# A change to a kernel

A Trainium2 kernel in raw Bass. Each change is traced through the code before it is run; then its result is given, and at the end why.

## The inputs

From the reference program:

~~~python
kernel_name = 'mk_prb_d1_jaxref_r8_c63ea5'
~~~

The reference program's inputs, by name, type and shape:

~~~text
L0_attn_x: float32 [4, 1024, 128]
L0_attn_W_attn: float32 [128, 384]
L0_attn_b_attn: float32 [384]
L0_attn_W_proj: float32 [128, 128]
L0_attn_b_proj: float32 [128]
L0_attn_score_gain: float32 []
L0_ffn_gate_w: float32 [128, 8]
L0_ffn_gate_b: float32 [8]
L0_ffn_w1: float32 [8, 128, 256]
L0_ffn_b1: float32 [8, 256]
L0_ffn_w2: float32 [8, 128, 256]
L0_ffn_b2: float32 [8, 256]
L0_ffn_wg: float32 [8, 256, 256]
L0_ffn_bg: float32 [8, 256]
L0_ffn_w3: float32 [8, 256, 128]
L0_ffn_b3: float32 [8, 128]
~~~

## The kernel

This version passes the check below. Parts that the changes do not touch are left out, as marked.

~~~python
from contextlib import ExitStack
import concourse.bass as bass
from concourse import mybir
F32 = mybir.dt.float32
BF16 = mybir.dt.bfloat16
I32 = mybir.dt.int32
ALU = mybir.AluOpType
ACT = mybir.ActivationFunctionType
AX = mybir.AxisListType.X
P = 128
LN_EPS = 1e-5
SMALL = 1e-6
HUGE = 1e30
TINY = 1e-37
HALF = 512
TERMS = ((0, 3, 0), (3, 5, 1), (5, 6, 2))
NK = 6
VW = 10
SUM_R, SUM_U = 8, 9
def wait(engine, semaphore, value):
    if isinstance(value, int) and value <= 0:
        return
    engine.wait_ge(semaphore, value)
def layer_kernel(nc, x, w_attn, b_attn, w_proj, b_proj, score_gain, gate_w, gate_b, w_expert, out):
    B, T, C = x.shape
    E, _, WW = w_expert.shape
    F = 2 * P
    H = 16
    D = C // H
    N = B * T
    NT = N // P
    TB = T // P
    assert C == P and D == 8 and F == 2 * P
    TOPK = 2
    R = 2 * P
    NX = (N * TOPK + E * (R - 1)) // R
    XW = C + 2
    IN_W1, IN_W2, IN_WG, IN_W3 = 0, F, 2 * F, 4 * F
    IN_B1, IN_B2, IN_BG, IN_B3 = 4 * F + 2 * C, 4 * F + 2 * C + 2, 4 * F + 2 * C + 4, 4 * F + 2 * C + 6
    assert WW == IN_B3 + C
    NQ = B * H // 4
# ... lines 42 to 54 stand in the diff
        for n in range(TB - 1):
            k, w = P * (n + 1), T - P * (n + 1)
            if w < HALF:
                short.append((g, n, k, w, n))
# ... lines 59 to 62 left out
        while short:
            a = short.pop(0)
            fits = [b for b in short if a[3] + b[3] == HALF]
            short.remove(fits[0])
            BY_HEAD[g].append([a, fits[0]])
# ... lines 68 to 115 stand in the diff
        def sb(name, shape, dt=F32):
            return ctx.enter_context(nc.sbuf_tensor(name, shape, dt))
        def sem(name):
            return ctx.enter_context(nc.semaphore(name))
        def dram(name, shape, dt=F32):
            return nc.dram_tensor(name, shape, dt, kind="Internal").ap()
# ... lines 122 to 127 left out
        ys_d = dram("weighted_y", [N * TOPK + NYB * R, C])
        ident = sb("ident", [P, P])
        tri = sb("earlier", [P, P])
        ones = sb("ones", [P, P])
        causal = sb("causal", [P, P])
        usel = sb("usel", [P, VW])
# ... lines 134 to 142 left out
        sel = sb("sel", [P, TB, C])
        bgate = sb("bgate", [P, E])
        bp = sb("bp", [P, C])
        gain = sb("gain", [P, 1])
        gsign = sb("gsign", [P, 4])
# ... lines 148 to 154 stand in the diff
        te = sb("te", [P, NX + 1], I32)
        gate_v = sb("gate_v", [P, 1])
        msum = sb("msum", [P, NQ, 4, MCOLS])
        weights = ExitStack()
# ... lines 159 to 168 stand in the diff
        qkf = x_t[:, :, :].rearrange("p n c -> p (n c)").rearrange("p (a s t) -> p a s t", a=2, s=2)
        early = weights.enter_context(ExitStack())
        xnb = [early.enter_context(nc.sbuf_tensor(f"xnb{i}", [P, TB, C], F32)) for i in range(2)]
        xnT = [early.enter_context(nc.sbuf_tensor(f"xnT{i}", [P, T], F32)) for i in range(2)]
        vb = [early.enter_context(nc.sbuf_tensor(f"vb{i}", [P, 4, TB, 4, VW], F32)) for i in range(2)]
        xnT_all = early.enter_context(nc.sbuf_tensor("xnT_all", [P, B, T], F32))
        early.close()
        parts = [weights.enter_context(nc.sbuf_tensor(f"parts{b}", [P, 2, 3, T], BF16)) for b in (0, 2)]
        weights.enter_context(nc.sbuf_tensor("rest_of_vb", [P, 2 * (TB * C + T + 4 * TB * 4 * VW) - 6 * T], F32))
# ... lines 178 to 186 stand in the diff
        w_in, w_ffn = sem("small_weights_in"), [sem(f"expert_in{i}") for i in range(NWB)]
        x_in, w_late = [sem("x_in0"), sem("x_in1")], sem("late_weights_in")
        xn_ready = [sem("xn_ready_vec"), sem("xn_ready_pool")]
        s_gain = sem("gain_sign")
        ln_v, ln_s = sem("ln_vector"), sem("ln_sqrt")
        xnb_ready, tr_done, xnT_ready = sem("xnb_ready"), sem("xn_transposed"), sem("xnT_ready")
# ... lines 193 to 196 left out
        part_a, part_b = sem("part_rounded"), sem("second_part_rounded_vec")
        part_v, part_p = [[sem(f"{n}_{e}") for e in ("pool", "vec")] for n in ("part_rest", "last_part_rounded")]
        part_out = [sem(f"parts_stored{b}") for b in range(B)]
        v_out = [sem("v_stored0"), sem("v_stored1")]
        route, r_mm, r_exp = sem("route"), sem("route_mm"), sem("route_exp")
# ... lines 202 to 223 stand in the diff
        phase = ExitStack()
        def tmp(name, shape, dt=F32):
            return phase.enter_context(nc.sbuf_tensor(name, shape, dt))
        st = tmp("st", [P, TB, 6])
# ... lines 228 to 232 left out
        rt = [tmp(f"rt{i}", [P, NT, E]) for i in range(6)]
        rs = tmp("rs", [P, 12, NT])
        rx = tmp("rx", [P, NX + 1, E])
        rxs = tmp("rxs", [P, NX + 1])
# ... lines 237 to 251 stand in the diff
        junk = {e: [tmp(f"junk_{e}{i}", [P, HALF], BF16) for i in range(2)] for e in "VA"}
        QS = [tmp(f"QS{i}", [P, 2, T], BF16) for i in range(2)]
        KS = [tmp(f"KS{i}", [P, 2, T], BF16) for i in range(2)]
        in_rows = [slice(64 * r, 64 * r + NK * D) for r in range(2)]
        VS = [tmp(f"VS{i}", [P, TB, 4, VW]) for i in range(2)]
# ... lines 257 to 262 left out
        VG = C + E
# ... lines 264 to 271 left out
        bank_of = lambda *who: bank[PLACE[who] % NBANK // 2][:, PLACE[who] % NBANK % 2, :]
        score = lambda n: bank_of("score", n)
        piece = lambda m: bank_of("piece", m)
        acc = bank[3][:, 1, :]
# ... lines 276 to 286 left out
        def wait_bank(engine, *who):
            if PLACE[who] >= NBANK:
                engine.wait_ge(*last_read(takers[PLACE[who] - NBANK]))
# ... lines 290 to 318 left out
        def _(sp):
# ... lines 320 to 365 left out
                sp.wait_ge(part_out[b], 96)
            def load_expert(i):
                if i % 3 == 0:
# ... lines 369 to 398 stand in the diff
                    wait(sp, fin_v, 7 * b)
                    wait(sp, proj, CH * b)
# ... lines 401 to 416 stand in the diff
                            tiles = slice(b * TB, (b + 1) * TB)
                            sp.dma_start(gat[:, k, tiles, :], y_v[:, k, tiles, :]).then_inc(gathered[b], 16)
            for par in range(2):
                sp.wait_ge(s_out[par], 32 * (NQ // 2 - 1) + par)
                sp.wait_ge(y_out[par], 64 * (NQ // 2 - 1) + par)
# ... lines 422 to 450 left out
        def _(pool):
# ... lines 452 to 488 left out
            def scatter(k, t):
                if t == 0:
                    wait(pool, xs_out, 16 * k * NT)
                    pool.iota(xn_row[:, :, C], [[P, NT]], base=k * N, channel_multiplier=1,
                              allow_small_or_imprecise_dtypes=True).then_inc(row_end, 1)
                    pool.tensor_copy(xn_row[:, :, C + 1], prob[:, :, k]).then_inc(row_end, 1)
                    pool.wait_ge(row_end, 2 * k + 2)
                pool.indirect_dma_start(xs_d, bass.IndirectOffsetOnAxis(pos[:, k, t:t + 1], 0),
                                        xn_row[:, t, :], None).then_inc(xs_out, 16)
            def x_and_bias(b):
                pool.wait_ge(x_again, 16)
                pool.wait_ge(w_late, 48)
                some = xr[:, b * TB:(b + 1) * TB, :]
                pool.tensor_tensor(some, some, bp[:, :].unsqueeze(1).to_broadcast([P, TB, C]), ALU.add).then_inc(res_x, 1)
            def times_scale(b):
# ... lines 504 to 554 stand in the diff
        @block.scalar
        def _(act):
            act.dma_start(wa[:, 0:3 * C], w_attn).then_inc(w_in, 16)
# ... lines 558 to 584 left out
            for b, n in rounds:
# ... lines 586 to 600 left out
                for s in (1, 0):
                    if n == 0:
                        act.wait_ge(qk_f, 2 * b + 4 - s)
                    else:
# ... lines 605 to 666 stand in the diff
            pe.wait_ge(w_in, 16 * 5)
            with pe.Fori(0, B // 2) as i:
                for par in range(2):
                    pe.wait_ge(xnb_ready, i * 2 + par + 1)
                    pe.wait_ge(v_ev, i * 2 + par + 1)
                    for t in range(TB):
                        last = pe.transpose(flat[par][:, t * P:(t + 1) * P], xnb[par][:, t, :], ident[:, :])
# ... lines 674 to 698 left out
            m_all = rt[4][:, :, :].rearrange("p t e -> p (t e)")
            pe.matmul(bank[1][:, 0, 0:NT * E], tri[:, :], m_all, start=True, stop=True).then_inc(r_mm, 1)
# ... lines 701 to 780 stand in the diff
                                at = (c * (TB // CH) + t) * P
# ... lines 782 to 803 stand in the diff
            for c in range(CH):
                for n in range(c * TB // CH, (c + 1) * TB // CH):
                    last = pe.matmul(flat[1][:, n * P:(n + 1) * P], sel[:, n, :], fw[:, 0, :], start=True, stop=True)
                last.then_inc(rb_mm, 1)
            for c in range(CH):
                pe.wait_ge(yn_ready, NE + c + 1)
                for n in range(c * TB // CH, (c + 1) * TB // CH):
                    last = pe.matmul(flat[2][:, n * C:(n + 1) * C], yT[:, n * P:(n + 1) * P], wp[:, :], start=True, stop=True)
                last.then_inc(proj, 1)
        @block.vector
        def _(vec):
# ... lines 815 to 950 left out
            vec.wait_ge(s_gain, 2)
            vec.reciprocal(gsign[:, 2:3], gsign[:, 1:2]).then_inc(s_gain, 1)
# ... lines 953 to 973 stand in the diff
                vec.tensor_scalar(fw[:, 2, :], fw[:, 1, :], 2.0 / T, SMALL, ALU.mult, ALU.add).then_inc(fin_v, 1)
                vec.wait_ge(fin_v, at + 2)
                vec.scalar_tensor_tensor(fw[:, 1, :], fw[:, 2, :], gsign[:, 3:4], fw[:, 2, :], ALU.mult, ALU.mult).then_inc(fin_v, 1)
                vec.wait_ge(fin_v, at + 3)
                vec.tensor_tensor(fw[:, 2, :], fw[:, 1, :], fw[:, 1, :], ALU.mult).then_inc(fin_v, 1)
# ... lines 979 to 984 left out
            def experts_in(b, k):
                vec.wait_ge(gathered[b], 16 * TOPK)
# ... lines 987 to 1018 stand in the diff
                        vec.tensor_tensor(some, bank_of("proj", CH * b + c).rearrange("p (t c) -> p t c", c=C), some,
                                          ALU.add).then_inc(res_y, 1)
            piece_sums(vec, NE, mrow)
            vec.wait_ge(res_x, B)
            for k in range(TOPK):
                for b in range(B_POOL, B):
                    experts_in(b, k)
            vec.wait_ge(sums_in, 16 * (2 * NE + 2 + 4))
            vec.wait_ge(ms_t, B)
            vec.wait_ge(sc_out, 16 * NE)
# ... lines 1029 to 1041 left out
def expert_rows(np, w1, b1, w2, b2, wg, bg, w3, b3):
    E, C, F = w1.shape
# ... lines 1044 to 1065 left out
~~~

## The check

Each version is built for the chip and then run in the instruction-level simulator with its race detector on. The run must end, and the outputs must be finite and agree with the reference within bounds. A version can fail by a data race, a semaphore race, a deadlock, NaN or inf, wrong values, a read of memory that it has not written, or a refusal by the build. The simulator fills memory that was never written with NaN and refuses most reads of bytes that still belong to an earlier tile. The race detector takes semaphore waits and drains, with what follows from them, as order. Queue order serves between TensorE's matmuls and transposes, except in the row-tile case below; on another engine it does not order a compute instruction's write after an earlier compute instruction's read, whatever the distance. It also counts as data races, when nothing orders them, two engines on one PSUM bank and 32-partition quadrant, reads included; two matmuls from different row tiles of one tiling mode into one bank and quadrant; and two Pool instructions in which different Q7 cores both read or both write the same 16 partitions, the cores being counted from each operand's start partition. A wait on an engine's compute instruction covers its earlier compute instructions. Most reads of SBUF or PSUM bytes last written under another tensor's name are refused, padding included.

## Change 1, to the kernel above

~~~diff
--- before.py
+++ after.py
@@ -42,13 +42,13 @@
     CH = T // HALF
     STEPS = [(c, j) for c in range(CH) for j in range(TB) if P * j < HALF * (c + 1)]
     NS = len(STEPS)
-    NH = 2 * NS
     LOW = [max(0, P * j - HALF * c) for c, j in STEPS]
     DIAG = [P * j >= HALF * c for c, j in STEPS]
-    ALL = NQ * NH
+    ENDS = [max(k for k in range(NS) if STEPS[k][0] == c) for c in range(CH)]
+    ALL = NQ * NS
     MASKS = [0]
-    for s in range(ALL):
-        MASKS.append(MASKS[-1] + DIAG[s % NH // 2])
+    for n in range(ALL):
+        MASKS.append(MASKS[-1] + DIAG[n % NS])
     BY_HEAD, MCOLS = [[] for _ in range(4)], TB - 1
     for g in range(4):
         short = []
@@ -68,48 +68,47 @@
     PIECES = [piece for p in range(2) for pair in zip(BY_HEAD[2 * p], BY_HEAD[2 * p + 1]) for piece in pair]
     MCOLS += (TB - 1) // 2
     NP = len(PIECES)
-    ENDS = [max(k for k in range(NS) if STEPS[k][0] == c) for c in range(CH)]
-    LAST = [2 * max(k for k in range(NS) if STEPS[k][0] == c) + 1 for c in range(CH)]
-    PLAN = ["A", "V", "VA", "VA", "V", "VA", "VA", "VA", "", "V", "", "", "V", "", "", "",
-            "V", "VA", "V", "VA", "VA", "VA", "V", "VA"]
+    PLAN = ["VA", "VAV", "VAV", "VAVA", "V", "V", "V", "V", "VA", "VAV", "VAV", "VAVA"]
     EARLY = 3
-    plan = lambda q, h: PLAN[h].replace("A", "V") if q < EARLY else PLAN[h]
+    plan = lambda n: PLAN[n % NS].replace("A", "V") if n < EARLY * NS else PLAN[n % NS]
     PIECE_AT, PIECE_COUNT = [[] for _ in range(ALL)], [{"V": 0, "A": 0}]
-    for s in range(ALL):
-        for e in plan(s // NH, s % NH):
-            PIECE_AT[s].append((len(PIECE_COUNT) - 1, e))
+    for n in range(ALL):
+        for e in plan(n):
+            PIECE_AT[n].append((len(PIECE_COUNT) - 1, e))
             PIECE_COUNT.append({k: v + (k == e) for k, v in PIECE_COUNT[-1].items()})
     assert len(PIECE_COUNT) - 1 == NP * NQ
-    PIECE_ENGINE = [e for of_x in PIECE_AT for _, e in of_x]
-    R_POOL = {1, 3, 5, 7, 8, 10, 12, 14, 15, 19, 21, 23}
-    RLAG, AVLAG = 2, 5
-    NU, NW = 8, 8
+    PIECE_ENGINE = [e for of_n in PIECE_AT for _, e in of_n]
     SCATTERS = TOPK * NT
-    by_pool = lambda y: y >= SCATTERS and y % NH in R_POOL
+    PER_STEP = 2
+    POOL_SQUARES = [(1,), (1,), (1,), (1,), (0,), (0,), (0,), (0, 1), (), (1,), (1,), (1,)]
+    by_pool = lambda n, p: n * PER_STEP >= SCATTERS and p in POOL_SQUARES[n % NS]
+    NU, AVLAG = 4, 2
     NXT, NWB, NYB = 6, 3, 4
-    STAGES = ("tx", "m1", "m2", "ga", "gb", "my")
-    FFN_FROM, FFN_TO, EVAC = SCATTERS + 5, ALL - 22, 1
-    TURNS = [(i, n) for p in range(0, NX, 2) for n in STAGES for i in (p, p + 1) if i < NX]
-    FFN_AT = [[] for _ in range(ALL + 2 * AVLAG)]
-    X_OF = {}
+    NPAIR = -(-NX // 2)
+    tiles_of = lambda p: range(2 * p, min(2 * p + 2, NX))
+    TURNS = []
+    for p in range(NPAIR):
+        TURNS += [("tx", p)] + [("m", i) for i in tiles_of(p)] + [("ga", p), ("gb", p), ("my", p)]
+    FFN_FROM, FFN_TO = SCATTERS // PER_STEP + 3, ALL - 12
+    FFN_AT, STEP_OF = [[] for _ in range(ALL + AVLAG + 2)], {}
     for k, turn in enumerate(TURNS):
-        X_OF[turn] = FFN_FROM + k * (FFN_TO - FFN_FROM) // len(TURNS)
-        FFN_AT[X_OF[turn]].append(turn)
+        STEP_OF[turn] = FFN_FROM + k * (FFN_TO - FFN_FROM) // len(TURNS)
+        FFN_AT[STEP_OF[turn]].append(turn)
     NE = B - 1
-    HEADS_X = 4 * NH
-    SIDE = [HEADS_X * (b + 1) for b in range(NE)]
-    X_BIAS = SCATTERS + 14
-    S_SUMS, S_TURN, S_SCALE, S_MOVE, S_TIMES, S_PROJ = 6, 10, 12, 14, 24, 28
-    side = lambda x, by: [b for b in range(NE) if SIDE[b] + by == x]
+    SIDE = [4 * NS * (b + 1) for b in range(NE)]
+    BIAS_FROM = SCATTERS // PER_STEP + 6
+    S_SUMS, S_TURN, S_SCALE, S_MOVE, S_TIMES, S_PROJ = 3, 5, 6, 7, 12, 14
+    side = lambda n, by: [b for b in range(NE) if SIDE[b] + by == n]
     NBANK = 7
     takers = []
-    for s in range(ALL):
-        takers += [("score", 2 * s + r) for r in range(2)] + [("piece", m) for m, _ in PIECE_AT[s]]
-        takers += [(n, i) for i, n in FFN_AT[s]]
-        takers += [("sums", b) for b in side(s, S_TURN)]
-        takers += [("proj", CH * b + c) for c in range(CH) for b in side(s, S_PROJ + 2 * c)]
+    for n in range(ALL):
+        takers += [("piece", m) for m, _ in PIECE_AT[n]] + [("score", 4 * n + g) for g in range(4)]
+        for kind, i in FFN_AT[n]:
+            takers += [("m1", i), ("m2", i)] if kind == "m" else [(kind, i)]
+        takers += [("sums", b) for b in side(n, S_TURN)]
+        takers += [("proj", CH * b + c) for c in range(CH) for b in side(n, S_PROJ + c)]
     PLACE = {who: k for k, who in enumerate(takers)}
-    NE = B - 1
+    B_POOL = 2
     ROUTE_M, ROUTE_PLACES, ROUTE_STEPS = 12, 29, 32
     ctx = ExitStack()
     with ctx:
@@ -148,7 +147,7 @@
         xn_row = sb("xn_row", [P, NT, XW])
         xn = xn_row[:, :, 0:C]
         xt_all = sb("xt_all", [P, 2 * NXT, XW])
-        row_to = [sb(f"row_to{i}", [P, 2], I32) for i in range(NYB)]
+        row_to = [sb(f"row_to{i}", [P, 4], I32) for i in range(2)]
         logit = sb("logit", [P, NT, E])
         prob = sb("prob", [P, NT, 2])
         pos = sb("pos", [P, 2, NT], I32)
@@ -159,10 +158,10 @@
         def late(name, shape, dt=F32):
             return weights.enter_context(nc.sbuf_tensor(name, shape, dt))
         wb = [late(f"wb{i}", [P, WW]) for i in range(NWB)]
-        xT = [late(f"xT{i}", [P, R]) for i in range(2)]
+        xT = [late(f"xT{i}", [P, 2, R]) for i in range(2)]
         x1 = [late(f"x1_{i}", [P, 2, R]) for i in range(2)]
-        zT = [late(f"zT{i}", [P, 2, R]) for i in range(2)]
-        sT = [late(f"sT{i}", [P, 2, R]) for i in range(2)]
+        zT = [late(f"zT{i}", [P, 2, 2, R]) for i in range(2)]
+        sT = [late(f"sT{i}", [P, 2, 2, R]) for i in range(2)]
         weights.close()
         xr = xn
         x_t = weights.enter_context(nc.sbuf_tensor("x_t", [P, NT, C], F32))
@@ -178,9 +177,11 @@
         parts.append(weights.enter_context(nc.sbuf_tensor("parts3", [P, 2, 3, T], BF16)))
         weights.close()
         gat = sb("gat", [P, 2, NT, C])
+        pad = NWB * WW + 2 * (2 * R + 2 * R + 4 * R + 4 * R) - 2 * NT * C
+        sb("rest_of_ffn", [P, pad])
         mrow, sums, fw = sb("mrow", [P, 1, H, TB]), sb("sums", [P, 2, P]), sb("fw", [P, 3, P])
         yT, scale = sb("yT", [P, T]), sb("scale", [P, T])
-        sb("rest_of_early", [P, 2 * (TB * C + T + 4 * TB * 4 * VW) + B * T - NT * C - 6 * P - 2 * T])
+        sb("rest_of_early", [P, 2 * (TB * C + T + 4 * TB * 4 * VW) + B * T - NT * C - 6 * P - 2 * T - pad])
         xt = [xt_all[:, 2 * i:2 * i + 2, :] for i in range(NXT)]
         bank = [ctx.enter_context(nc.psum_tensor(f"bank{i}", [P, 2, HALF], F32)) for i in range(4)]
         c_pool, c_vec = sem("constants_pool"), sem("constants_vec")
@@ -202,22 +203,21 @@
         z_out, row_end, xs_out = sem("xs_emptied"), sem("row_ends"), sem("xs_scattered")
         qk_in = [sem("quad_in0"), sem("quad_in1")]
         s_ready, u_ready, w_done, w_mask = sem("scores_ready"), sem("u_ready"), sem("w_done"), sem("w_masked")
-        r_ready = [sem(f"r_ready{i}") for i in range(NW)]
-        r_used, u_used = sem("r_used"), sem("u_used")
+        r_ready = [sem(f"r_ready{i}") for i in range(NU)]
+        used = sem("u_and_r_used")
         acc_ev = sem("acc_evacuated")
         y_out, s_out = [sem("y_stored0"), sem("y_stored1")], [sem("sums_stored0"), sem("sums_stored1")]
         p_ready, p_used = sem("piece_ready"), {"V": sem("piece_used_vec"), "A": sem("piece_used_act")}
         fx = [sem(f"ffn_x_in{i}") for i in range(NXT)]
-        fy = [sem(f"ffn_y_out{i}") for i in range(NYB)]
-        mm = {n: sem(f"ffn_{n}_done") for n in STAGES}
-        ev = {n: sem(f"ffn_{n}_evacuated") for n in STAGES}
+        fy = [sem(f"ffn_y_out{i}") for i in range(2)]
+        mm = {n: sem(f"ffn_{n}_done") for n in ("tx", "m1", "m2", "ga", "gb", "my")}
+        ev = {n: sem(f"ffn_{n}_evacuated") for n in ("tx", "m1", "m2", "ga", "gb", "my")}
         row_set = sem("rows_to")
         m_row = sem("piece_sums_by_row")
         sums_in, fin_v, ms_t, rb_mm = sem("sums_in"), sem("scales_vec"), sem("ms_transposed"), sem("scales_by_row")
         sc_out, sc_in = sem("scales_stored"), sem("scales_in")
         y_in, yn_ready, proj = [sem(f"y_in{b}") for b in range(B)], sem("yn_ready"), sem("proj")
         x_again, res_x, res_y = sem("x_in_again"), sem("x_and_bias"), sem("attention_added")
-        B_POOL = 2
         res_p, res_v = sem("experts_added_pool"), sem("experts_added_vec")
         gathered = [sem(f"gathered{b}") for b in range(B)]
         res_out = sem("result_out")
@@ -237,15 +237,15 @@
         rc = tmp("rc", [P, E, NLIM])
         rce = tmp("rce", [P, 4, E])
         phase.close()
-        phase.enter_context(nc.sbuf_tensor("before_rest", [P, NU * 2 * HALF], F32))
+        phase.enter_context(nc.sbuf_tensor("before_rest", [P, NU * 4 * HALF], F32))
         rest = [tmp(f"rest{i}", [P, 2, T]) for i in range(2)]
-        tmp("before_parts1", [P, NW * 2 * HALF - 4 * T])
+        tmp("before_parts1", [P, NU * 4 * HALF - 4 * T])
         parts.insert(1, tmp("parts1", [P, 2, 3, T], BF16))
         phase.close()
-        U = [tmp(f"U{i}", [P, 2, HALF]) for i in range(NU)]
-        W = [tmp(f"W{i}", [P, 2, HALF]) for i in range(NW)]
+        U = [tmp(f"U{i}", [P, 4, HALF]) for i in range(NU)]
+        W = [tmp(f"W{i}", [P, 4, HALF]) for i in range(NU)]
         yq = [tmp(f"yq{i}", [P, CH, HALF]) for i in range(2)]
-        yb = [tmp(f"yb{i}", [P, 2, C]) for i in range(NYB)]
+        yb = [tmp(f"yb{i}", [P, 4, C]) for i in range(2)]
         assert 2 * CH * HALF + NYB * 2 * C <= 3 * T
         if 3 * T - 2 * CH * HALF - NYB * 2 * C:
             tmp("rest_of_parts", [P, 3 * T - 2 * CH * HALF - NYB * 2 * C])
@@ -369,30 +369,32 @@
                     chosen[:] = nc.values_load_multi_w_load_instructions(
                         te[0:1, i:i + 3], engines=[mybir.EngineType.SP],
                         min_val=0, max_val=E - 1, skip_runtime_bounds_check_because="te is a minimum with E - 1")[1]
-                wait(sp, mm["my"], i - NWB + 1)
+                if i >= NWB:
+                    sp.wait_ge(mm["my"], (i - NWB) // 2 + 1)
                 sp.dma_start(wb[i % NWB][:, :], w_expert[bass.ds(chosen[i % 3], 1)].rearrange("a p n -> p (a n)")).then_inc(w_ffn[i % NWB], 16)
             def load_tokens(i):
-                wait(sp, row_set, i - NXT + 1)
+                if i >= NXT:
+                    sp.wait_ge(row_set, (i - NXT) // 2 + 1)
                 sp.dma_start(xt[i % NXT].rearrange("p m c -> p (m c)"), xs_t[i].rearrange("p m c -> p (m c)")).then_inc(fx[i % NXT], 16)
             chosen = []
-            W_AT = [X_OF[i, "m1"] - 10 if i < NWB else X_OF[i - NWB, "my"] + 1 for i in range(NX)]
-            T_AT = [max(SCATTERS + 2, X_OF[i, "tx"] - 6) for i in range(NX)]
-            for x in range(ALL):
-                q, at = divmod(x, NH)
-                if at == 6 and 0 < q < NQ - 1:
+            W_AT = [STEP_OF["m", i] - 8 if i < NWB else STEP_OF["my", (i - NWB) // 2] + 1 for i in range(NX)]
+            T_AT = [max(SCATTERS // PER_STEP + 1, STEP_OF["tx", i // 2] - 4) for i in range(NX)]
+            for n in range(ALL):
+                q, at = divmod(n, NS)
+                if at == 3 and 0 < q < NQ - 1:
                     store_quad(q - 1, (q - 1) % 2)
-                    sp.wait_ge(u_used, q * NH)
+                    sp.wait_ge(used, q * NS)
                     load_quad(q + 1, (q - 1) % 2)
                 for i in range(NX):
-                    if W_AT[i] == x:
+                    if W_AT[i] == n:
                         load_expert(i)
-                    if T_AT[i] == x:
+                    if T_AT[i] == n:
                         if i == 0:
                             sp.wait_ge(xs_out, 16 * SCATTERS)
                         load_tokens(i)
-                if x == SCATTERS + 8:
+                if n == SCATTERS // PER_STEP + 4:
                     sp.dma_start(xr[:, :, :], x_v).then_inc(x_again, 16)
-                for b in side(x, S_SUMS + 1):
+                for b in side(n, S_SUMS + 1):
                     for par in range(2):
                         sp.wait_ge(s_out[par], 64 * (b + 1) + par)
                         sp.wait_ge(y_out[par], 128 * (b + 1) + par)
@@ -401,16 +403,16 @@
                     for k in range(2):
                         sp.dma_start(sums[:, k, :], s_d[k, b * H:(b + 1) * H].rearrange("h (n t) -> (h n) t", t=P)).then_inc(sums_in, 16)
                     sp.dma_start(yT[:, :], y_d[b * H:(b + 1) * H].rearrange("h d t -> (h d) t")).then_inc(y_in[b], 16)
-                for b in side(x, S_MOVE):
+                for b in side(n, S_MOVE):
                     sp.wait_ge(fin_v, 7 * (b + 1))
                     sp.dma_start(r_d[b].rearrange("h n t -> (h n) t"), fw[:, 0, :]).then_inc(sc_out, 16)
                     sp.wait_ge(sc_out, 16 * (b + 1))
                     wait(sp, yn_ready, b)
                     sp.dma_start(scale[:, :], r_d[b].rearrange("h (a n) t -> h a (n t)", a=1).to_broadcast([H, D, T]),
                                  ).then_inc(sc_in, 16)
-                if x == FFN_TO + 5:
-                    for k in range(NYB):
-                        sp.wait_ge(fy[k], 32 * len(range(k, NX, NYB)))
+                if n == FFN_TO + 4:
+                    for k in range(2):
+                        sp.wait_ge(fy[k], 32 * sum(len(tiles_of(p)) for p in range(k, NPAIR, 2)))
                     y_v = ys_d[0:TOPK * N].rearrange("(k t p) c -> p k t c", k=TOPK, p=P)
                     for b in range(B):
                         for k in range(TOPK):
@@ -504,51 +506,51 @@
                 pool.wait_ge(y_in[b], 16)
                 pool.wait_ge(sc_in, 16 * (b + 1))
                 pool.tensor_tensor(yT[:, :], yT[:, :], scale[:, :], ALU.mult).then_inc(yn_ready, 1)
-            def give_back(i):
-                k = i % NYB
-                pool.wait_ge(ev["my"], i + 1)
-                wait(pool, fy[k], 32 * (i // NYB))
-                pool.tensor_copy(row_to[k][:, :], xt[i % NXT][:, :, C]).then_inc(row_set, 1)
-                pool.wait_ge(row_set, i + 1)
-                for m in range(2):
-                    pool.indirect_dma_start(ys_d, bass.IndirectOffsetOnAxis(row_to[k][:, m:m + 1], 0),
-                                            yb[k][:, m, :], None).then_inc(fy[k], 16)
+            def rows_of_pair(p):
+                k, i, m = p % 2, 2 * p % NXT, len(tiles_of(p))
+                pool.wait_ge(ev["my"], p + 1)
+                wait(pool, fy[k], 64 * (p // 2))
+                pool.tensor_copy(row_to[k][:, 0:2 * m], xt_all[:, 2 * i:2 * i + 2 * m, C]).then_inc(row_set, 1)
+                pool.wait_ge(row_set, p + 1)
+            def give_back(p, m):
+                k = p % 2
+                pool.indirect_dma_start(ys_d, bass.IndirectOffsetOnAxis(row_to[k][:, m:m + 1], 0),
+                                        yb[k][:, m, :], None).then_inc(fy[k], 16)
             def experts_in(b, k):
                 pool.wait_ge(gathered[b], 16 * TOPK)
                 pool.wait_ge(res_y, CH * (b + 1))
                 wait(pool, res_p, b * TOPK + k)
                 tiles = slice(b * TB, (b + 1) * TB)
                 pool.tensor_tensor(xr[:, tiles, :], xr[:, tiles, :], gat[:, k, tiles, :], ALU.add).then_inc(res_p, 1)
-            for x in range(ALL):
-                if x < SCATTERS:
-                    scatter(x // NT, x % NT)
-                if DIAG[x % NH // 2]:
-                    pool.wait_ge(w_done, 2 * (x + 1))
-                    pool.tensor_tensor(W[x % NW][:, :, 0:P], W[x % NW][:, :, 0:P],
-                                       causal[:, :].unsqueeze(1).to_broadcast([P, 2, P]), ALU.mult).then_inc(w_mask, 1)
-                y = x - 1
-                if by_pool(y):
-                    w = HALF - LOW[y % NH // 2]
-                    if DIAG[y % NH // 2]:
-                        pool.wait_ge(w_mask, MASKS[y + 1])
-                    else:
-                        pool.wait_ge(w_done, 2 * (y + 1))
-                    pool.tensor_tensor(W[y % NW][:, :, 0:w], W[y % NW][:, :, 0:w], W[y % NW][:, :, 0:w],
-                                       ALU.mult).then_inc(r_ready[y % NW], 1)
-                for i, n in FFN_AT[x - EVAC - 1] if x > EVAC else []:
-                    if n == "my":
-                        give_back(i)
-                if x >= X_BIAS and (x - X_BIAS) % 4 == 0 and (x - X_BIAS) // 4 < B:
-                    x_and_bias((x - X_BIAS) // 4)
-                for b in side(x, S_SUMS):
+            for n in range(ALL):
+                for k in range(n * PER_STEP, min(SCATTERS, (n + 1) * PER_STEP)):
+                    scatter(k // NT, k % NT)
+                for back in range(1, 5):
+                    for kind, p in FFN_AT[n - back] if n >= back else []:
+                        if kind == "my":
+                            if back == 1:
+                                rows_of_pair(p)
+                            if back <= 2 * len(tiles_of(p)):
+                                give_back(p, back - 1)
+                slot, w = W[n % NU], HALF - LOW[n % NS]
+                if DIAG[n % NS]:
+                    pool.wait_ge(w_done, 4 * (n + 1))
+                    pool.tensor_tensor(slot[:, :, 0:P], slot[:, :, 0:P],
+                                       causal[:, :].unsqueeze(1).to_broadcast([P, 4, P]), ALU.mult).then_inc(w_mask, 1)
+                for p in range(2):
+                    if by_pool(n, p):
+                        if DIAG[n % NS]:
+                            pool.wait_ge(w_mask, MASKS[n + 1])
+                        else:
+                            pool.wait_ge(w_done, 4 * n + 2 * p + 2)
+                        some = slot[:, 2 * p:2 * p + 2, 0:w]
+                        pool.tensor_tensor(some, some, some, ALU.mult).then_inc(r_ready[n % NU], 1)
+                if n >= BIAS_FROM and (n - BIAS_FROM) % 2 == 0 and (n - BIAS_FROM) // 2 < B:
+                    x_and_bias((n - BIAS_FROM) // 2)
+                for b in side(n, S_SUMS):
                     piece_sums(pool, b, mrow)
-                for b in side(x, S_TIMES):
+                for b in side(n, S_TIMES):
                     times_scale(b)
-            w = HALF - LOW[NH // 2 - 1]
-            if by_pool(ALL - 1):
-                pool.wait_ge(w_mask, MASKS[ALL])
-                pool.tensor_tensor(W[(ALL - 1) % NW][:, :, 0:w], W[(ALL - 1) % NW][:, :, 0:w], W[(ALL - 1) % NW][:, :, 0:w],
-                                   ALU.mult).then_inc(r_ready[(ALL - 1) % NW], 1)
             for b in range(B_POOL):
                 for k in range(TOPK):
                     experts_in(b, k)
@@ -605,62 +607,65 @@
                         act.wait_ge(part_v[b // 2], 2 * par + 2 - s)
                     act.copy(parts[b][:, s, n, :], rest[par][:, s, :] if n else qkf[:, par, s, :]).then_inc(part_a, 1)
             act.wait_ge(route, ROUTE_STEPS)
-            def evacuate(i, n):
-                par, w = i % 2, wb[i % NWB]
-                from_bank = bank_of(n, i)
-                if n in ("tx", "m1", "ga", "gb"):
-                    act.wait_ge(mm[n], i + 1)
-                if n == "tx":
-                    wait(act, mm["m2"], i - 1)
-                    act.copy(xT[par][:, :], from_bank[:, 0:R]).then_inc(ev[n], 1)
-                if n == "m1":
-                    wait(act, ev["m2"], i - 1)
+            def evacuate(kind, k):
+                if kind == "tx":
+                    n = len(tiles_of(k))
+                    act.wait_ge(mm["tx"], k + 1)
+                    wait(act, mm["m2"], 2 * k - 2)
+                    act.copy(xT[k % 2][:, 0:n, :].rearrange("p m t -> p (m t)"), bank_of("tx", k)[:, 0:n * R]).then_inc(ev["tx"], 1)
+                if kind == "m":
+                    act.wait_ge(mm["m1"], k + 1)
+                    wait(act, ev["m2"], k - 1)
                     for h in range(2):
-                        last = act.activation(x1[par][:, h, :], from_bank[:, h * R:(h + 1) * R], ACT.Identity,
-                                              bias=w[:, IN_B1 + h:IN_B1 + h + 1])
-                    last.then_inc(ev[n], 1)
-                if n in ("ga", "gb"):
-                    h = n == "gb"
-                    wait(act, mm["my"], i - 1)
-                    act.activation(sT[par][:, int(h), :], from_bank[:, 0:R], ACT.Silu,
-                                   bias=w[:, IN_BG + h:IN_BG + h + 1]).then_inc(ev[n], 1)
-            for x in range(ALL + AVLAG):
-                if x < ALL:
-                    w = HALF - LOW[x % NH // 2]
-                    wait(act, u_used, x - NU + 1)
-                    for r in range(2):
-                        act.wait_ge(s_ready, 2 * x + r + 1)
-                        act.activation(U[x % NU][:, r, 0:w], score(2 * x + r)[:, 0:w], ACT.Relu).then_inc(u_ready, 1)
-                    for m, e in PIECE_AT[x]:
-                        if e == "A":
-                            act.wait_ge(p_ready, m + 1)
-                            k_th, at = PIECE_COUNT[m]["A"], 0
-                            wait(act, p_used["A"], k_th - 1)
-                            for g, n, k, w, col in PIECES[m % NP]:
-                                last = act.activation(junk["A"][k_th % 2][:, at:at + w], piece(m)[:, at:at + w], ACT.Relu,
-                                                      accum_out=msum[:, m // NP, g, col:col + 1])
-                                at += w
-                            last.then_inc(p_used["A"], 1)
-                y = x - RLAG
-                if 0 <= y < ALL and not by_pool(y):
-                    w = HALF - LOW[y % NH // 2]
-                    if DIAG[y % NH // 2]:
-                        act.wait_ge(w_mask, MASKS[y + 1])
-                    else:
-                        act.wait_ge(w_done, 2 * (y + 1))
-                    act.activation(W[y % NW][:, :, 0:w], W[y % NW][:, :, 0:w], ACT.Square).then_inc(r_ready[y % NW], 1)
-                for i, n in FFN_AT[x - EVAC] if x >= EVAC else []:
-                    evacuate(i, n)
-                z = x - AVLAG
-                if z >= 0 and z % NH in LAST:
-                    q = z // NH
-                    act.wait_ge(u_used, z + 1)
+                        last = act.activation(x1[k % 2][:, h, :], bank_of("m1", k)[:, h * R:(h + 1) * R], ACT.Identity,
+                                              bias=wb[k % NWB][:, IN_B1 + h:IN_B1 + h + 1])
+                    last.then_inc(ev["m1"], 1)
+                if kind in ("ga", "gb"):
+                    h = int(kind == "gb")
+                    act.wait_ge(mm[kind], k + 1)
+                    wait(act, mm["my"], k - 1)
+                    for i in tiles_of(k):
+                        last = act.activation(sT[k % 2][:, h, i % 2, :], bank_of(kind, k)[:, i % 2 * R:(i % 2 + 1) * R], ACT.Silu,
+                                              bias=wb[i % NWB][:, IN_BG + h:IN_BG + h + 1])
+                    last.then_inc(ev[kind], 1)
+            for n in range(ALL + AVLAG + 2):
+                y = n - AVLAG - 1
+                if y >= 0 and y % NS in ENDS:
+                    q = y // NS
+                    act.wait_ge(used, y + 1)
                     if q == 0:
                         act.wait_ge(part_out[1], 96)
                     if q >= 2:
                         act.wait_ge(y_out[q % 2], 64 * (q // 2) + q % 2)
                         act.wait_ge(s_out[q % 2], 32 * (q // 2) + q % 2)
-                    act.copy(yq[q % 2][:, STEPS[z % NH // 2][0], :], acc).then_inc(acc_ev, 1)
+                    act.copy(yq[q % 2][:, STEPS[y % NS][0], :], acc).then_inc(acc_ev, 1)
+                for kind, i in FFN_AT[n - 1] if n else []:
+                    evacuate(kind, i)
+                if n < ALL:
+                    for m, e in PIECE_AT[n]:
+                        if e == "A":
+                            act.wait_ge(p_ready, m + 1)
+                            k_th, at = PIECE_COUNT[m]["A"], 0
+                            wait(act, p_used["A"], k_th - 1)
+                            for g, _, _, w, col in PIECES[m % NP]:
+                                last = act.activation(junk["A"][k_th % 2][:, at:at + w], piece(m)[:, at:at + w], ACT.Relu,
+                                                      accum_out=msum[:, m // NP, g, col:col + 1])
+                                at += w
+                            last.then_inc(p_used["A"], 1)
+                    w = HALF - LOW[n % NS]
+                    wait(act, used, n - NU + 1)
+                    for g in range(4):
+                        act.wait_ge(s_ready, 4 * n + g + 1)
+                        act.activation(U[n % NU][:, g, 0:w], score(4 * n + g)[:, 0:w], ACT.Relu).then_inc(u_ready, 1)
+                y = n - 1
+                for p in range(2):
+                    if 0 <= y < ALL and not by_pool(y, p):
+                        if DIAG[y % NS]:
+                            act.wait_ge(w_mask, MASKS[y + 1])
+                        else:
+                            act.wait_ge(w_done, 4 * y + 2 * p + 2)
+                        some = W[y % NU][:, 2 * p:2 * p + 2, 0:HALF - LOW[y % NS]]
+                        act.activation(some, some, ACT.Square).then_inc(r_ready[y % NU], 1)
         @block.tensor
         def _(pe):
             pe.wait_ge(c_pool, 13)
@@ -701,80 +706,91 @@
             pe.matmul(bank[1][:, 1, 0:NT * E], ones[:, :], m_all, start=True, stop=True).then_inc(r_mm, 1)
             with pe.Fori(2, B) as b:
                 k_and_q(b)
-            def average(y, src, of_u):
-                q, h = divmod(y, NH)
-                c, j = STEPS[h // 2]
-                lo = LOW[h // 2]
+            def average(n, p, of_u):
+                q, (c, j), lo = n // NS, STEPS[n % NS], LOW[n % NS]
                 for r in range(2):
-                    g = h % 2 * 2 + r
+                    g = 2 * p + r
                     last = pe.matmul(acc[32 * g:32 * g + VW, lo:HALF],
-                                     usel[:, :] if of_u else VS[q % 2][:, j, g, :], src[:, r, 0:HALF - lo],
-                                     start=(j == 0 and not of_u), stop=(h // 2 in ENDS and of_u),
+                                     usel[:, :] if of_u else VS[q % 2][:, j, g, :],
+                                     (U if of_u else W)[n % NU][:, g, 0:HALF - lo],
+                                     start=(j == 0 and of_u == bool(p)), stop=(n % NS in ENDS and of_u != bool(p)),
                                      skip_group_check=True)
                 return last
-            def ffn(i, n):
-                par, w, to = i % 2, wb[i % NWB], bank_of(n, i)
-                if n == "tx":
-                    pe.wait_ge(fx[i % NXT], 16 * (i // NXT + 1))
-                if n == "m1":
-                    pe.wait_ge(w_ffn[i % NWB], 16 * (i // NWB + 1))
-                    pe.wait_ge(ev["tx"], i + 1)
-                if n in ("ga", "gb"):
-                    pe.wait_ge(ev["m2"], i + 1)
-                if n == "my":
-                    pe.wait_ge(ev["ga"], i + 1)
-                    pe.wait_ge(ev["gb"], i + 1)
-                wait_bank(pe, n, i)
-                if n == "tx":
-                    for m in range(2):
-                        last = pe.transpose(to[:, m * P:(m + 1) * P], xt[i % NXT][:, m, 0:C], ident[:, :])
-                if n in ("m1", "m2"):
-                    at = IN_W1 if n == "m1" else IN_W2
-                    for h in range(2):
-                        last = pe.matmul(to[:, h * R:(h + 1) * R], w[:, at + h * P:at + (h + 1) * P], xT[par][:, :],
-                                         start=True, stop=True)
-                if n in ("ga", "gb"):
-                    for k in range(2):
-                        at = IN_WG + k * F + (n == "gb") * P
-                        last = pe.matmul(to[:, 0:R], w[:, at:at + P], zT[par][:, k, :], start=(k == 0), stop=(k == 1))
-                if n == "my":
-                    for m in range(2):
-                        at = slice(m * C, (m + 1) * C)
-                        pe.matmul(to[:, at], ones[0:1, 0:P], w[0:1, IN_B3:IN_B3 + C], start=True, stop=False)
-                        for k in range(2):
-                            last = pe.matmul(to[:, at], sT[par][:, k, m * P:(m + 1) * P],
-                                             w[:, IN_W3 + k * C:IN_W3 + (k + 1) * C], start=False, stop=(k == 1))
-                last.then_inc(mm[n], 1)
+            def ffn(kind, k):
+                if kind == "m":
+                    w, moving = wb[k % NWB], xT[k // 2 % 2][:, k % 2, :]
+                    pe.wait_ge(w_ffn[k % NWB], 16 * (k // NWB + 1))
+                    pe.wait_ge(ev["tx"], k // 2 + 1)
+                    for part, at in (("m1", IN_W1), ("m2", IN_W2)):
+                        wait_bank(pe, part, k)
+                        for h in range(2):
+                            last = pe.matmul(bank_of(part, k)[:, h * R:(h + 1) * R], w[:, at + h * P:at + (h + 1) * P], moving,
+                                             start=True, stop=True)
+                        last.then_inc(mm[part], 1)
+                    return
+                to = bank_of(kind, k)
+                if kind in ("ga", "gb"):
+                    pe.wait_ge(ev["m2"], tiles_of(k)[-1] + 1)
+                if kind == "my":
+                    pe.wait_ge(ev["ga"], k + 1)
+                    pe.wait_ge(ev["gb"], k + 1)
+                wait_bank(pe, kind, k)
+                for i in tiles_of(k):
+                    w, at = wb[i % NWB], i % 2 * R
+                    if kind == "tx":
+                        pe.wait_ge(fx[i % NXT], 16 * (i // NXT + 1))
+                        for m in range(2):
+                            last = pe.transpose(to[:, at + m * P:at + (m + 1) * P], xt[i % NXT][:, m, 0:C], ident[:, :])
+                    if kind in ("ga", "gb"):
+                        for h in range(2):
+                            in_w = IN_WG + h * F + (kind == "gb") * P
+                            last = pe.matmul(to[:, at:at + R], w[:, in_w:in_w + P], zT[k % 2][:, i % 2, h, :], start=(h == 0), stop=(h == 1))
+                    if kind == "my":
+                        for m in range(2):
+                            cols = slice(at + m * C, at + (m + 1) * C)
+                            pe.matmul(to[:, cols], ones[0:1, 0:P], w[0:1, IN_B3:IN_B3 + C], start=True, stop=False)
+                            for h in range(2):
+                                last = pe.matmul(to[:, cols], sT[k % 2][:, h, i % 2, m * P:(m + 1) * P],
+                                                 w[:, IN_W3 + h * C:IN_W3 + (h + 1) * C], start=False, stop=(h == 1))
+                last.then_inc(mm[kind], 1)
             pe.wait_ge(route, ROUTE_STEPS)
             pe.wait_ge(qk_f, 2 * B + 2)
-            for x in range(ALL + AVLAG):
-                q, h = divmod(x, NH)
-                par = q % 2
-                if x < ALL:
-                    c, j = STEPS[h // 2]
-                    lo, p = LOW[h // 2], h % 2
-                    if h == 0:
+            for n in range(ALL + AVLAG):
+                q, par = n // NS, n // NS % 2
+                if n < ALL:
+                    if n % NS == 0:
                         pe.wait_ge(qk_in[par], (q // 2 + 1) * (16 * 5))
-                    for r in range(2):
-                        wait_bank(pe, "score", 2 * x + r)
-                        pe.matmul(score(2 * x + r)[:, 0:HALF - lo], KS[par][in_rows[r], p, P * j:P * (j + 1)],
-                                  QS[par][in_rows[r], p, HALF * c + lo:HALF * (c + 1)], start=True, stop=True).then_inc(s_ready, 1)
-                    for m, _ in PIECE_AT[x]:
+                    for m, _ in PIECE_AT[n]:
                         wait_bank(pe, "piece", m)
                         at = 0
-                        for g, n, k, w, _ in PIECES[m % NP]:
-                            last = pe.matmul(piece(m)[:, at:at + w], QS[par][in_rows[g % 2], g // 2, P * n:P * (n + 1)],
+                        for g, t, k, w, _ in PIECES[m % NP]:
+                            last = pe.matmul(piece(m)[:, at:at + w], QS[par][in_rows[g % 2], g // 2, P * t:P * (t + 1)],
                                              KS[par][in_rows[g % 2], g // 2, k:k + w], start=True, stop=True)
                             at += w
                         last.then_inc(p_ready, 1)
-                    for i, n in FFN_AT[x]:
-                        ffn(i, n)
-                    for b in side(x, S_TURN):
+                    (c, j), lo = STEPS[n % NS], LOW[n % NS]
+                    for g in range(4):
+                        wait_bank(pe, "score", 4 * n + g)
+                        pe.matmul(score(4 * n + g)[:, 0:HALF - lo], KS[par][in_rows[g % 2], g // 2, P * j:P * (j + 1)],
+                                  QS[par][in_rows[g % 2], g // 2, HALF * c + lo:HALF * (c + 1)], start=True, stop=True).then_inc(s_ready, 1)
+                y = n - AVLAG
+                if y >= 0:
+                    pe.wait_ge(r_ready[y % NU], 2 * (y // NU + 1))
+                    if STEPS[y % NS][1] == 0:
+                        wait(pe, acc_ev, y // NS * CH + STEPS[y % NS][0])
+                    average(y, 0, False)
+                    average(y, 1, True)
+                    average(y, 0, True)
+                    average(y, 1, False).then_inc(used, 1)
+                if n < ALL:
+                    for kind, i in FFN_AT[n]:
+                        ffn(kind, i)
+                    for b in side(n, S_TURN):
                         pe.wait_ge(m_row, TB * (b + 1))
                         wait_bank(pe, "sums", b)
                         pe.transpose(bank_of("sums", b)[:, 0:P], mrow[:, 0, :, :].rearrange("p h n -> p (h n)"), ident[:, :]).then_inc(ms_t, 1)
                     for c in range(CH):
-                        for b in side(x, S_PROJ + 2 * c):
+                        for b in side(n, S_PROJ + c):
                             pe.wait_ge(yn_ready, b + 1)
                             wait_bank(pe, "proj", CH * b + c)
                             for t in range(TB // CH):
@@ -782,22 +798,11 @@
                                 last = pe.matmul(bank_of("proj", CH * b + c)[:, t * C:(t + 1) * C], yT[:, at:at + P], wp[:, :],
                                                  start=True, stop=True)
                             last.then_inc(proj, 1)
-                y, z = x - AVLAG, x - AVLAG - 1
-                if y >= 0:
-                    pe.wait_ge(r_ready[y % NW], y // NW + 1)
-                if z >= 0 and z % NH not in LAST:
-                    average(z, U[z % NU], True).then_inc(u_used, 1)
-                if y >= 0:
-                    if STEPS[y % NH // 2][1] == 0 and y % 2 == 0:
-                        wait(pe, acc_ev, y // NH * CH + STEPS[y % NH // 2][0])
-                    average(y, W[y % NW], False).then_inc(r_used, 1)
-                    if y % NH in LAST:
-                        average(y, U[y % NU], True).then_inc(u_used, 1)
             for e in "VA":
                 wait(pe, p_used[e], PIECE_COUNT[-1][e])
-            pe.wait_ge(w_done, 2 * ALL)
+            pe.wait_ge(w_done, 4 * ALL)
             pe.wait_ge(res_y, CH * NE)
-            pe.wait_ge(ev["my"], NX)
+            pe.wait_ge(ev["my"], NPAIR)
             pe.wait_ge(m_row, B * TB)
             pe.transpose(bank[0][:, 0, 0:P], mrow[:, 0, :, :].rearrange("p h n -> p (h n)"), ident[:, :]).then_inc(ms_t, 1)
             pe.wait_ge(fin_v, 7 * B)
@@ -953,21 +958,21 @@
             vec.wait_ge(s_gain, 4)
             vec.tensor_tensor(gsign[:, 3:4], gsign[:, 2:3], gsign[:, 2:3], ALU.mult).then_inc(s_gain, 1)
             vec.wait_ge(s_gain, 5)
-            def evacuate(i, n):
-                par, w, from_bank = i % 2, wb[i % NWB], bank_of(n, i)
-                if n == "m2":
-                    vec.wait_ge(mm[n], i + 1)
-                    vec.wait_ge(ev["m1"], i + 1)
-                    wait(vec, mm["gb"], i - 1)
+            def evacuate(kind, k):
+                if kind == "m":
+                    vec.wait_ge(mm["m2"], k + 1)
+                    vec.wait_ge(ev["m1"], k + 1)
+                    wait(vec, mm["gb"], k // 2 - 1)
                     for h in range(2):
-                        last = vec.scalar_tensor_tensor(zT[par][:, h, :], from_bank[:, h * R:(h + 1) * R],
-                                                        w[:, IN_B2 + h:IN_B2 + h + 1], x1[par][:, h, :], ALU.add, ALU.mult)
-                    last.then_inc(ev[n], 1)
-                if n == "my":
-                    vec.wait_ge(mm[n], i + 1)
-                    wait(vec, fy[i % NYB], 32 * (i // NYB))
-                    vec.tensor_tensor(yb[i % NYB][:, :, :], from_bank[:, 0:2 * C].rearrange("p (m c) -> p m c", c=C),
-                                      xt[i % NXT][:, :, C + 1:C + 2].to_broadcast([P, 2, C]), ALU.mult).then_inc(ev[n], 1)
+                        last = vec.scalar_tensor_tensor(zT[k // 2 % 2][:, k % 2, h, :], bank_of("m2", k)[:, h * R:(h + 1) * R],
+                                                        wb[k % NWB][:, IN_B2 + h:IN_B2 + h + 1], x1[k % 2][:, h, :], ALU.add, ALU.mult)
+                    last.then_inc(ev["m2"], 1)
+                if kind == "my":
+                    n, i = 2 * len(tiles_of(k)), 2 * (2 * k % NXT)
+                    vec.wait_ge(mm["my"], k + 1)
+                    wait(vec, fy[k % 2], 64 * (k // 2))
+                    vec.tensor_tensor(yb[k % 2][:, 0:n, :], bank_of("my", k)[:, 0:n * C].rearrange("p (m c) -> p m c", c=C),
+                                      xt_all[:, i:i + n, C + 1:C + 2].to_broadcast([P, n, C]), ALU.mult).then_inc(ev["my"], 1)
             def scales(at, ms):
                 vec.tensor_tensor(fw[:, 1, :], sums[:, 1, :], ms, ALU.add).then_inc(fin_v, 1)
                 vec.wait_ge(fin_v, at + 1)
@@ -987,32 +992,32 @@
                 wait(vec, res_v, (B - B_POOL) * k)
                 tiles = slice(b * TB, (b + 1) * TB)
                 vec.tensor_tensor(xr[:, tiles, :], xr[:, tiles, :], gat[:, k, tiles, :], ALU.add).then_inc(res_v, 1)
-            for x in range(ALL):
-                for m, e in PIECE_AT[x]:
+            for n in range(ALL):
+                for m, e in PIECE_AT[n]:
                     if e == "V":
                         vec.wait_ge(p_ready, m + 1)
                         k_th, at = PIECE_COUNT[m]["V"], 0
                         wait(vec, p_used["V"], k_th - 1)
-                        for g, n, k, w, col in PIECES[m % NP]:
+                        for g, _, _, w, col in PIECES[m % NP]:
                             last = vec.tensor_scalar(junk["V"][k_th % 2][:, at:at + w], piece(m)[:, at:at + w], 0.0, None,
                                                      ALU.max, ALU.add, accum_out=msum[:, m // NP, g, col:col + 1])
                             at += w
                         last.then_inc(p_used["V"], 1)
-                w = HALF - LOW[x % NH // 2]
-                wait(vec, r_used, x - NW + 1)
-                for r in range(2):
-                    vec.wait_ge(u_ready, 2 * x + r + 1)
-                    vec.scalar_tensor_tensor(W[x % NW][:, r, 0:w], score(2 * x + r)[:, 0:w], 0.0,
-                                             U[x % NU][:, r, 0:w], ALU.max, ALU.mult).then_inc(w_done, 1)
-                for i, n in FFN_AT[x - EVAC] if x >= EVAC else []:
-                    evacuate(i, n)
-                for b in side(x, S_SCALE):
+                for kind, i in FFN_AT[n - 1] if n else []:
+                    evacuate(kind, i)
+                w = HALF - LOW[n % NS]
+                wait(vec, used, n - NU + 1)
+                for g in range(4):
+                    vec.wait_ge(u_ready, 4 * n + g + 1)
+                    vec.scalar_tensor_tensor(W[n % NU][:, g, 0:w], score(4 * n + g)[:, 0:w], 0.0,
+                                             U[n % NU][:, g, 0:w], ALU.max, ALU.mult).then_inc(w_done, 1)
+                for b in side(n, S_SCALE):
                     vec.wait_ge(sums_in, 32 * (b + 1))
                     vec.wait_ge(ms_t, b + 1)
                     wait(vec, sc_out, 16 * b)
                     scales(7 * b, bank_of("sums", b)[:, 0:P])
                 for c in range(CH):
-                    for b in side(x, S_PROJ + 2 * c + 1):
+                    for b in side(n, S_PROJ + c + 1):
                         vec.wait_ge(proj, CH * b + c + 1)
                         vec.wait_ge(res_x, b + 1)
                         some = xr[:, b * TB + c * TB // CH:b * TB + (c + 1) * TB // CH, :]
~~~

### Trace

1. The diff, in order.
- Constants: `NH` goes, `ALL = NQ * NS`. `MASKS`, `ENDS`, a 12-entry `PLAN`, and `POOL_SQUARES` are new. `NU` becomes 4, `AVLAG` 2, `TURNS` is by pairs, and the side offsets are `S_PROJ = 14`, `S_TURN = 5`, `S_SCALE = 6`.
- `takers`: per step pieces, then four scores, then FFN, sums, proj. `NBANK = 7` stays.
- SBUF: `row_to`, `xT`, `zT`, `sT`, `pad`, `rest_of_ffn`, and U/W as 4 slots of 4 heads; `yb` as 2 by 4.
- Semaphores: `used` replaces `u_used`/`r_used`; `fy` has 2; `r_ready` has 4.
- SP: loads are gated by pairs. Pool: masks four heads, squares pairs, `rows_of_pair`, `give_back(p, m)`.
- ACT: `evacuate` by pairs, new order in the step. PE: `average(n, p, of_u)`, `ffn(kind, k)`, new order. VectorE: pieces, FFN, scores, scale, proj.

2. Sizes. `PLAN` has 12 entries and the old one 24. T=1024 gives TB=8, CH=2, NS=4+8=12. The `parts` list has four batches, so B=4, NQ=16, ALL=192, NT=32, SCATTERS=64. Pieces per head: widths 128·(1+...+7)=3584=7·512, so NP=28. The new `PLAN` holds 2+3+3+4+1+1+1+1+2+3+3+4=29-1: the entries before index 8 sum to 16, and the rest to 12, so 28. The assertion on `PIECE_COUNT` holds.

3. Space. U: 4·4·512=8192 floats, as 8·2·512 before. Late buffers: WW=1286+128=1414, 3·1414+6144=10386; `gat` takes 8192, so `pad`=2194. `rest_of_early`: 2·(1024+1024+1280)+4096-4096-768-2048-2194=1646, positive. `gat` plus `rest_of_ffn` hold as many floats as the late buffers, and `mrow` starts behind `sT`.

4. Does `acc` lose a partial sum? `start=(j == 0 and of_u == bool(p))` is true for (p=0, W) and (p=1, U), the first calls for quadrants 0,1 and 2,3. The others have no start. The Trainium skill's page on PSUM clears bits per bank and 32-partition quadrant, so the four groups do not touch each other. At j=0 `lo` is 0 for both c, so full columns are started. Closed.

5. Are U and W ready for PE? `pe.wait_ge(r_ready[y % NU], 2 * (y // NU + 1))`: both pairs increment once per step. For y=0 that is 2; for y=4, 4. The p=1 square waits `w_done` 4n+4, or the mask, which waits the same. `w_done` follows `u_ready`, so U is covered too. Reuse: ACT and VectorE wait `used` n-3; for n=4 that is 1, the averages of step 0. Safe.

6. `acc` evacuation. ENDS are 3 and 11. ACT reads at n=y+3 with `used` >= y+1; PE's average of step 4 waits `acc_ev` 1 at PE step 6. ACT evacuates at its step 6 start, needing `used` 4 from PE step 5. The last one, y=191, falls at n=194, inside range(196). No cycle.

7. FFN. `load_expert(3)` waits `mm["my"]` 1, the pair holding tile 0. `load_tokens(6)` waits `row_set` 1, after `ev["my"]`. `give_back` issues one scatter a call, four for a full pair, giving 64 on `fy[k]`, and the next user of `yb[k]` waits `64 * (p // 2)`. Each is consistent. FFN turns span steps 35 to 178, with at most six turns per pair, about one turn a step.

8. Banks. PE takes them in the order of `takers`, which agrees with its issue order: pieces, scores, FFN, sums, proj. `wait_bank` holds a taker until the reader of the taker 7 places before is done. Can a taker need a bank whose reader comes later in that reader's own queue than something the taker feeds?
Pieces: with four pieces at n, score g=3 needs piece 0 of the same step. VectorE and ACT read pieces before scores. Fine.
FFN of n-1: with four pieces, score 1 needs m1 and score 2 needs m2 of n-1. ACT evacuates FFN_AT[n-1] before its relus, and VectorE before its score loop. Fine.

9. Proj. PE issues ("proj", 2b+c) at `side(n, S_PROJ + c)`, SIDE[0]=48. So c=0 comes at n=62, after that step's FFN, and is the last taker of step 62 (c=1 belongs to 63). Step 63: 63 % 12 = 3, `PLAN[3]` is "VAVA", and 63 >= 36 changes no count. The takers behind proj 0 are:
- +1 to +4: four pieces,
- +5: score 252, +6: score 253, +7: score 254.

So PE's `wait_bank(pe, "score", 254)` waits for the reading of proj 0. The body of `last_read` is left out, but the bank's only reader is VectorE's addition `bank_of("proj", CH * b + c)`, which increments `res_y`.

10. Where does VectorE perform it? Under `side(n, S_PROJ + c + 1)`: for c=0, n=63. In the step it stands after `for g in range(4): vec.wait_ge(u_ready, 4 * n + g + 1)`. At g=2 the wait is `u_ready` >= 255. ACT gives that after `act.wait_ge(s_ready, 4 * n + g + 1)`, also 255. PE gives `s_ready` 255 only with score 254, which waits for `res_y` 1. VectorE's queue is strict FIFO, so the addition cannot pass the blocked score. The ring is PE score 254 -> VectorE proj 0 -> VectorE score 254 -> ACT relu 254 -> PE score 254.

11. Could another increment of `res_y` break it? The printed ones are all in this addition. Before the change a step had two scores and at most two pieces, so proj at step 28 met only four takers by step 29. The other new places: proj c=1 at 63, read at 64, where 64 % 12 = 4 has one piece and four scores: five takers, no ring. Sums at 53, read at 54: one piece and four scores, again five; an m2 there would wait, but VectorE's scores of 54 are already issued by PE. Only proj c=0 closes the ring, and it does so for b=0 first.

12. Weighing. Arithmetic, slots, space and accumulation flags hold. Step 10's ring rests on program order and counts alone, so it occurs on every schedule. No certain race was found before step 63. The forecast is a hang at step 63, with PE, ACT and VectorE waiting on one another.

Verdict before the run: it deadlocks (chance of passing: 4 in 100).

### Result

The version deadlocked.

~~~text
DeadlockException: Deadlock detected!
simulate(): machine quiescent with 47 timeline(s) still parked — deadlock:
  core 0 I-12661: parked on SemWait { wait: SyncWait { sync_type: semaphore, id: 147, ant_name: Some("u_ready"), wait_mode: sem_ge_imm, wait_value: Some(255), wait_reg: None }, receive_overhead_ns: 7 }
  core 0 I-1363: parked on SemWait { wait: SyncWait { sync_type: semaphore, id: 148, ant_name: Some("w_done"), wait_mode: sem_ge_imm, wait_value: Some(256), wait_reg: None }, receive_overhead_ns: 35 }
  core 0 I-14802: parked on SemWait { wait: SyncWait { sync_type: semaphore, id: 176, ant_name: Some("ffn_my_done"), wait_mode: sem_ge_imm, wait_value: Some(4), wait_reg: None }, receive_overhead_ns: 0 }
  core 0 I-3189: parked on SemWait { wait: SyncWait { sync_type: semaphore, id: 146, ant_name: Some("scores_ready"), wait_mode: sem_ge_imm, wait_value: Some(255), wait_reg: None }, receive_overhead_ns: 8 }
[cut]
~~~

## Trying a fix

Steps 9 and 10 found this fault. `u_ready` 255 is VectorE before score 254, `scores_ready` 255 is ACT, and `w_done` 256 is Pool's mask of step 63. PE's wait is not in the cut message. The repair must read proj 0 before VectorE's score loop.

~~~diff
--- before.py
+++ after.py
@@ -1007,4 +1007,11 @@
                     evacuate(kind, i)
                 w = HALF - LOW[n % NS]
+                for c in range(CH):
+                    for b in side(n, S_PROJ + c + 1):
+                        vec.wait_ge(proj, CH * b + c + 1)
+                        vec.wait_ge(res_x, b + 1)
+                        some = xr[:, b * TB + c * TB // CH:b * TB + (c + 1) * TB // CH, :]
+                        vec.tensor_tensor(some, bank_of("proj", CH * b + c).rearrange("p (t c) -> p t c", c=C), some,
+                                          ALU.add).then_inc(res_y, 1)
                 wait(vec, used, n - NU + 1)
                 for g in range(4):
@@ -1017,11 +1024,4 @@
                     wait(vec, sc_out, 16 * b)
                     scales(7 * b, bank_of("sums", b)[:, 0:P])
-                for c in range(CH):
-                    for b in side(n, S_PROJ + c + 1):
-                        vec.wait_ge(proj, CH * b + c + 1)
-                        vec.wait_ge(res_x, b + 1)
-                        some = xr[:, b * TB + c * TB // CH:b * TB + (c + 1) * TB // CH, :]
-                        vec.tensor_tensor(some, bank_of("proj", CH * b + c).rearrange("p (t c) -> p t c", c=C), some,
-                                          ALU.add).then_inc(res_y, 1)
             piece_sums(vec, NE, mrow)
             vec.wait_ge(res_x, B)
~~~

At step 63 VectorE now needs only `proj` 1, which PE gives at step 62 without score 254, and `res_x` 1 from Pool's earlier steps. The addition then frees the bank for score 254. Batches 1 and 2 meet the same phase. The sums bank is safe, since no score of step 54 waits for it. No count or space changes. The remaining risk is a race or a wrong value beyond step 63, which the hang kept from showing. Chance of passing: 85 in 100.

The patched version passed the check.

The run confirms the cure: the check passes with the addition ahead of the score loop; the patched version was not run on a chip. "must read proj 0 before" goes too far: by the counts `S_PROJ = 15` would serve too, untried. "needs only" omits step 63's pieces, still ahead of the addition. Given up: the scores now stand behind proj's waits. The `S_SCALE` read still follows the scores, safe only by count.

## Why change 1 failed

The rule comes from the code: `wait_bank` holds a taker until the taker seven places earlier has been read, so that reader may not stand behind work that needs the later taker. In the earlier kernel the two scores were the first takers after proj, so neither reached its bank. A chip would hang too, since program order and semaphore counts alone close the ring and the Trainium skill makes VectorE's queue strict FIFO (not run).

The trace in hindsight. The verdict was right, and by the real cause. Steps 9 and 10 decided it, and both hold. Step 1 is wrong to call `MASKS` and `ENDS` new: the earlier kernel has both. The diff recounts `MASKS` by whole steps and only moves `ENDS`, and the forecast does not rest on either. Step 11's "only four takers" for the old kernel leaves out the FFN turns, which came behind the scores and pieces of that step and do not change the conclusion. The body of `last_read` was left out, and step 9 said so; step 2 took B=4 from the `parts` list though the inputs give both it and T=1024, and the counts of step 63 in the message agree with them. The deadlock settles the doubt of step 11 whether another increment of `res_y` could open the ring: none did. No second fault was named, and the patched version's pass shows none behind the ring.

To carry over. When a change puts more takers of a rotating set of PSUM banks into one step, count from each taker to the one that reuses its bank, and check that the reader does not stand, on its in-order queue, behind work that needs that later taker.
